# First full raw-Bass version of the fused mLSTM cross-attention and ternary-weight FFN layer, with hand-placed semaphores on all five engines

A Trainium2 kernel in raw Bass, reviewed for correctness before it was run.

## The reference

~~~python
import numpy as np
import jax
import jax.numpy as jnp
def _softmax(x, axis=-1):
    return jax.nn.softmax(x, axis=axis)
def _gelu(x):
    return jax.nn.gelu(x, approximate=True)
def _silu(x):
    return jax.nn.silu(x)
def _sigmoid(x):
    return jax.nn.sigmoid(x)
def _layernorm(x, axis=-1, eps=1e-05):
    m = jnp.mean(x, axis=axis, keepdims=True)
    v = jnp.var(x, axis=axis, keepdims=True)
    return (x - m) / jnp.sqrt(v + eps)
def _scatter_add(tgt, idx, src, axis=0):
    return tgt.at[idx].add(src)
def _segment_sum(src, seg, n):
    return jax.ops.segment_sum(src, seg, n)
kernel_name = 'mk_xattn_ffn_d1_seqx_r8_abd9f0'
def setup_inputs(seed: int=0):
    np.random.seed(seed)
    _w = jnp.asarray
    def _rec_inputs():
        import jax
        import jax.numpy as jnp
        _rk = jax.random.key(seed)
        x = -0.0002928 + 1 * jax.random.normal(jax.random.fold_in(_rk, 1), (16, 64, 256), jnp.float32)
        _lenS = 64 - jax.random.randint(jax.random.fold_in(_rk, 7), (16,), 0, max(1, 64 // 4) + 1, jnp.int32)
        _lenS2 = 64 - jax.random.randint(jax.random.fold_in(_rk, 8), (16,), 0, max(1, 64 // 4) + 1, jnp.int32)
        _ctx_2048P = jax.random.normal(jax.random.fold_in(_rk, 11), (16, 16, 256), jnp.float32)
        _ctx_2048c = jax.random.dirichlet(jax.random.fold_in(_rk, 511), 0.3 * jnp.ones((16,), jnp.float32), (16, 64))
        _ctx_2048t = jnp.einsum('bsk,bkd->bsd', _ctx_2048c, _ctx_2048P)
        _ctx_2048t = _ctx_2048t * jax.lax.rsqrt(jnp.mean(jnp.square(_ctx_2048t)) + 1e-12) * 0.953939
        ctx_2048 = -1.39393e-06 + 0.999914 * (_ctx_2048t + 0.3 * jax.random.normal(jax.random.fold_in(_rk, 611), (16, 64, 256), jnp.float32))
        return (x, ctx_2048)
    x, ctx_2048 = _rec_inputs()
    def _L0_xattn_setup():
        import jax, jax.numpy as jnp
        import numpy as np
        B, S, E, NH = (2, 128, 256, 16)
        DH = E // NH
        EPS = 1e-06
        def _mlstm_forward(q, k, v, Wi, bi, Wf, bf, ln_scale):
            b, s, e = q.shape
            nh = Wi.shape[1]
            dh = e // nh
            x = jnp.concatenate([q, k, v], axis=-1)
            ig = (x @ Wi + bi).transpose(0, 2, 1)[..., None]
            fg = (x @ Wf + bf).transpose(0, 2, 1)[..., None]
            split = lambda t: t.reshape(b, s, nh, dh).transpose(0, 2, 1, 3)
            qh, kh, vh = (split(q), split(k), split(v))
            log_f = jax.nn.log_sigmoid(fg)
            log_f_cum = jnp.concatenate([jnp.zeros((b, nh, 1, 1), q.dtype), jnp.cumsum(log_f, axis=2)], axis=2)
            fg_mat = log_f_cum - jnp.transpose(log_f_cum, (0, 1, 3, 2))
            ltr = jnp.tril(jnp.ones((s, s), dtype=bool))
            log_fg = jnp.where(ltr, fg_mat[:, :, 1:, 1:], -jnp.inf)
            log_D = log_fg + jnp.transpose(ig, (0, 1, 3, 2))
            max_log_D = jnp.max(log_D, axis=-1, keepdims=True)
            D = jnp.exp(log_D - max_log_D)
            qk = jnp.einsum('bhsd,bhtd->bhst', qh, kh) / jnp.sqrt(jnp.asarray(dh, q.dtype))
            C = qk * D
            normalizer = jnp.maximum(jnp.abs(C.sum(-1, keepdims=True)), jnp.exp(-max_log_D))
            Cn = C / (normalizer + EPS)
            h = jnp.einsum('bhst,bhtd->bhsd', Cn, vh)
            mu = h.mean(-1, keepdims=True)
            var = ((h - mu) ** 2).mean(-1, keepdims=True)
            hn = (h - mu) * jax.lax.rsqrt(var + EPS)
            hn = hn * ln_scale.reshape(1, nh, 1, dh)
            return hn.transpose(0, 2, 1, 3).reshape(b, s, e)
        key = jax.random.key(seed)
        ks = jax.random.split(key, 6)
        q = jax.random.normal(ks[0], (B, S, E), dtype=jnp.float32)
        k = jax.random.normal(ks[1], (B, S, E), dtype=jnp.float32)
        v = jax.random.normal(ks[2], (B, S, E), dtype=jnp.float32)
        Wi = jax.random.normal(ks[3], (3 * E, NH), dtype=jnp.float32) * 0.02
        bi = jax.random.normal(ks[4], (NH,), dtype=jnp.float32) * 0.1
        Wf = jax.random.normal(ks[5], (3 * E, NH), dtype=jnp.float32) * 0.02
        bf = jnp.linspace(3.0, 6.0, NH, dtype=jnp.float32)
        ln_scale = jnp.ones((E,), dtype=jnp.float32)
        return {'q': q, 'k': k, 'v': v, 'Wi': Wi, 'bi': bi, 'Wf': Wf, 'bf': bf, 'ln_scale': ln_scale}
    _L0_xattn_all = _L0_xattn_setup()
    _L0_xattn_in = {k: v for k, v in _L0_xattn_all.items() if k in ('Wi', 'bi', 'Wf', 'bf', 'ln_scale')}
    del _L0_xattn_all
    def _L0_ffn_setup():
        import jax, jax.numpy as jnp
        import numpy as np
        N_EMBD = 256
        D_FF = 4 * N_EMBD
        BATCH, SEQ = (4, 256)
        EPS = 1e-05
        def rmsnorm(x):
            return x * jax.lax.rsqrt(jnp.mean(x * x, axis=-1, keepdims=True) + 1e-06)
        def activation_quant(x):
            scale = 127.0 / jnp.clip(jnp.max(jnp.abs(x), axis=-1, keepdims=True), EPS, None)
            return jnp.clip(jnp.round(x * scale), -128, 127) / scale
        def weight_quant(w):
            scale = 1.0 / jnp.clip(jnp.mean(jnp.abs(w)), EPS, None)
            return jnp.clip(jnp.round(w * scale), -1, 1) / scale
        def bitlinear(x, w):
            xn = rmsnorm(x)
            xq = xn + jax.lax.stop_gradient(activation_quant(xn) - xn)
            wq = w + jax.lax.stop_gradient(weight_quant(w) - w)
            return jnp.einsum('bsi,oi->bso', xq, wq)
        key = jax.random.key(seed)
        k0, k1, k2, k3 = jax.random.split(key, 4)
        x = jax.random.normal(k0, (BATCH, SEQ, N_EMBD), dtype=jnp.float32)
        s_in = 1.0 / np.sqrt(N_EMBD)
        s_ff = 1.0 / np.sqrt(D_FF)
        w1 = jax.random.normal(k1, (D_FF, N_EMBD), dtype=jnp.float32) * s_in
        w2 = jax.random.normal(k2, (D_FF, N_EMBD), dtype=jnp.float32) * s_in
        w3 = jax.random.normal(k3, (N_EMBD, D_FF), dtype=jnp.float32) * s_ff
        return {'x': x, 'w1': w1, 'w2': w2, 'w3': w3}
    _L0_ffn_all = _L0_ffn_setup()
    _L0_ffn_in = {k: v for k, v in _L0_ffn_all.items() if k in ('w1', 'w2', 'w3')}
    del _L0_ffn_all
    return {'x': x, 'ctx_2048': ctx_2048, 'L0_xattn_Wi': _L0_xattn_in['Wi'], 'L0_xattn_bi': _L0_xattn_in['bi'], 'L0_xattn_Wf': _L0_xattn_in['Wf'], 'L0_xattn_bf': _L0_xattn_in['bf'], 'L0_xattn_ln_scale': _L0_xattn_in['ln_scale'], 'L0_ffn_w1': _L0_ffn_in['w1'], 'L0_ffn_w2': _L0_ffn_in['w2'], 'L0_ffn_w3': _L0_ffn_in['w3']}
def reference(x, ctx_2048, L0_xattn_Wi, L0_xattn_bi, L0_xattn_Wf, L0_xattn_bf, L0_xattn_ln_scale, L0_ffn_w1, L0_ffn_w2, L0_ffn_w3):
    import jax
    import jax.numpy as jnp
    def _L0_xattn_ref(q, k, v, Wi, bi, Wf, bf, ln_scale):
        import jax, jax.numpy as jnp
        import numpy as np
        B, S, E, NH = (2, 128, 256, 16)
        DH = E // NH
        EPS = 1e-06
        def _mlstm_forward(q, k, v, Wi, bi, Wf, bf, ln_scale):
            b, s, e = q.shape
            nh = Wi.shape[1]
            dh = e // nh
            x = jnp.concatenate([q, k, v], axis=-1)
            ig = (x @ Wi + bi).transpose(0, 2, 1)[..., None]
            fg = (x @ Wf + bf).transpose(0, 2, 1)[..., None]
            split = lambda t: t.reshape(b, s, nh, dh).transpose(0, 2, 1, 3)
            qh, kh, vh = (split(q), split(k), split(v))
            log_f = jax.nn.log_sigmoid(fg)
            log_f_cum = jnp.concatenate([jnp.zeros((b, nh, 1, 1), q.dtype), jnp.cumsum(log_f, axis=2)], axis=2)
            fg_mat = log_f_cum - jnp.transpose(log_f_cum, (0, 1, 3, 2))
            ltr = jnp.tril(jnp.ones((s, s), dtype=bool))
            log_fg = jnp.where(ltr, fg_mat[:, :, 1:, 1:], -jnp.inf)
            log_D = log_fg + jnp.transpose(ig, (0, 1, 3, 2))
            max_log_D = jnp.max(log_D, axis=-1, keepdims=True)
            D = jnp.exp(log_D - max_log_D)
            qk = jnp.einsum('bhsd,bhtd->bhst', qh, kh) / jnp.sqrt(jnp.asarray(dh, q.dtype))
            C = qk * D
            normalizer = jnp.maximum(jnp.abs(C.sum(-1, keepdims=True)), jnp.exp(-max_log_D))
            Cn = C / (normalizer + EPS)
            h = jnp.einsum('bhst,bhtd->bhsd', Cn, vh)
            mu = h.mean(-1, keepdims=True)
            var = ((h - mu) ** 2).mean(-1, keepdims=True)
            hn = (h - mu) * jax.lax.rsqrt(var + EPS)
            hn = hn * ln_scale.reshape(1, nh, 1, dh)
            return hn.transpose(0, 2, 1, 3).reshape(b, s, e)
        return _mlstm_forward(q, k, v, Wi, bi, Wf, bf, ln_scale)
    def _L0_ffn_ref(x, w1, w2, w3):
        import jax, jax.numpy as jnp
        import numpy as np
        N_EMBD = 256
        D_FF = 4 * N_EMBD
        BATCH, SEQ = (4, 256)
        EPS = 1e-05
        def rmsnorm(x):
            return x * jax.lax.rsqrt(jnp.mean(x * x, axis=-1, keepdims=True) + 1e-06)
        def activation_quant(x):
            scale = 127.0 / jnp.clip(jnp.max(jnp.abs(x), axis=-1, keepdims=True), EPS, None)
            return jnp.clip(jnp.round(x * scale), -128, 127) / scale
        def weight_quant(w):
            scale = 1.0 / jnp.clip(jnp.mean(jnp.abs(w)), EPS, None)
            return jnp.clip(jnp.round(w * scale), -1, 1) / scale
        def bitlinear(x, w):
            xn = rmsnorm(x)
            xq = xn + jax.lax.stop_gradient(activation_quant(xn) - xn)
            wq = w + jax.lax.stop_gradient(weight_quant(w) - w)
            return jnp.einsum('bsi,oi->bso', xq, wq)
        h = jax.nn.silu(bitlinear(x, w1)) * bitlinear(x, w2)
        return bitlinear(h, w3)
    x = x + _L0_xattn_ref(_layernorm(x, axis=-1), ctx_2048, ctx_2048, L0_xattn_Wi, L0_xattn_bi, L0_xattn_Wf, L0_xattn_bf, L0_xattn_ln_scale)
    x = x + _L0_ffn_ref(_layernorm(x, axis=-1), L0_ffn_w1, L0_ffn_w2, L0_ffn_w3)
    return x
_drawn_inputs = setup_inputs
def setup_inputs(seed=0):
    import zlib
    import numpy as np
    out = dict(_drawn_inputs(seed))
    spreads = {'L0_xattn_ln_scale': (1.0, 0.2)}
    factors = {'L0_xattn_bi': 64.0, 'L0_xattn_Wf': 3.445}
    for name, (base, spread) in spreads.items():
        noise = np.random.default_rng([zlib.crc32(name.encode()), seed]).standard_normal(out[name].shape)
        drawn = base * np.exp(spread * noise) if base else spread * noise
        out[name] = jnp.asarray(drawn.astype(out[name].dtype))
    for name, factor in factors.items():
        out[name] = (out[name] * factor).astype(out[name].dtype)
    return out
~~~

## The kernel

A first version; none has passed the check yet.

The kernel runs the whole layer in one launch: layernorm, gates, the decay matrix, head normalisation, the residual, and an int8-style quantised FFN with ternary weights. The decay exponent is built on TensorE from three bf16 pieces of each fp32 term plus a mask, so ScalarE only takes an exp. Values are centred over the head dimension beforehand, so the head norm needs no mean. Rounding is done by adding 1536 into fp16 or 1.5·2^23 into fp32, and large buffers are reused once their first readers are done.

~~~python
from contextlib import ExitStack
import numpy as np
import concourse.bass as bass
from concourse import bass_isa, mybir
from concourse.alu_op_type import AluOpType as ALU
F32 = mybir.dt.float32
BF16 = mybir.dt.bfloat16
F16 = mybir.dt.float16
ACT = mybir.ActivationFunctionType
X = mybir.AxisListType.X
P = 128
B, S, E = 16, 64, 256
H, DH = 16, 16
FF = 4 * E
TOK = B * S
TILES = TOK // P
BPT = P // S
JE = E // P
JF = FF // P
PAIRS = H // 2
HALF = TILES // 2
CHUNKS = 2 * PAIRS
DV = DH + 1
PR = 2 * DV
GC = 2 * H
PIECES = 3
NG = HALF * H
MROW = S
GROW = 96
NEG = -1e30
LN_EPS, HEAD_EPS, RMS_EPS, Q_EPS = 1e-5, 1e-6, 1e-6, 1e-5
QMAX = 127.0
ROUND16 = 1536.0
ROUND32 = 12582912.0
LAG = 3
def constants():
    same = (np.arange(P)[:, None] // S) == (np.arange(P)[None, :] // S)
    tri = (same & (np.arange(P)[:, None] <= np.arange(P)[None, :])).astype(np.float32)
    parity = np.stack([(np.arange(P) // DH % 2 == h) for h in range(2)], 1).astype(np.float32)
    cf = np.concatenate([np.eye(P, dtype=np.float32), tri, -tri, parity], 1)
    cb = np.zeros((P, P + S + S), np.float32)
    for h in range(2):
        cb[np.arange(S), h * S + np.arange(S)] = 1.0
        cb[MROW + h * PIECES:MROW + (h + 1) * PIECES, h * S:(h + 1) * S] = 1.0
    cb[:S, P:P + S] = np.where(np.arange(S)[None, :] < np.arange(S)[:, None], NEG, 0.0)
    cb[GROW:GROW + PIECES, P + S:] = 1.0
    return cf, cb.astype(mybir.dt.np(BF16)), np.eye(P, dtype=np.float16)
def build(nc, x, ctxT, vpair, wgate, bgate, lnw, w1T, w2T, w3T, cf, cb, ch, out):
    x_v = x.rearrange("(t p) e -> p t e", p=P)
    out_v = out.rearrange("(t p) e -> p t e", p=P)
    ctx = ExitStack()
    with ctx:
        def sb(name, shape, dt=F32):
            return ctx.enter_context(nc.sbuf_tensor(name, shape, dt))
        def sem(name):
            return ctx.enter_context(nc.semaphore(name))
        bank = [ctx.enter_context(nc.psum_tensor(f"bank{i}", [P, 512], F32)) for i in range(8)]
        bank16 = [b[:, :].bitcast(F16) for b in bank]
        xs = sb("xs", [P, TILES, E])
        kT = sb("kT", [P, JE, TOK])
        vs = sb("vs", [P, B * PAIRS, DH])
        wg = sb("wg", [P, 3 * JE, GC])
        gbias = sb("gbias", [P, GC])
        lnb = sb("lnb", [P, E])
        w1f = sb("w1f", [P, JE * FF])
        w2f = sb("w2f", [P, JE * FF])
        w3f = sb("w3f", [P, JF * E])
        cfs = sb("cfs", [P, 3 * P + 2])
        cbs = sb("cbs", [P, P + 2 * S], BF16)
        id16 = sb("id16", [P, P], F16)
        ident, tri, ntri = (cfs[:, i * P:(i + 1) * P] for i in range(3))
        parity = cfs[:, 3 * P:3 * P + 2]
        mask_lhsT = cbs[0:MROW + 2 * PIECES, 0:P]
        mask_row = cbs[0:S, P:P + S]
        ones_rhs = cbs[GROW:GROW + PIECES, P + S:P + 2 * S]
        st = sb("st", [P, TILES, 6])
        mv = sb("mv", [P, TILES, 2])
        sd = sb("sd", [P, TILES])
        rstd = sb("rstd", [P, TILES])
        q = sb("q", [P, TILES, E])
        qT = sb("qT", [P, JE, TOK])
        wkv = sb("wkv", [P, JE, GC])
        ga = sb("ga", [P, 2, TILES, H])
        nabs = sb("nabs", [P, TILES, H])
        eab = sb("eab", [P, TILES, H])
        l1p = sb("l1p", [P, TILES, H])
        lf = sb("lf", [P, TILES, H])
        gm = sb("gm", [P, 2, P])
        mx = sb("mx", [P, P])
        nfm = sb("nfm", [P, P])
        res = sb("res", [P, 2, P])
        parts = sb("parts", [P, PIECES, 2, P], BF16)
        floor = sb("floor", [P, TILES * H])
        kbd = sb("kbd", [P, JE, 2, TOK])
        vsum = sb("vsum", [P, B * PAIRS])
        vbd = sb("vbd", [P, B * PAIRS, PR])
        factors = sb("factors", [P, B * PAIRS * P], BF16)
        D = sb("D", [P, 2, 512])
        C = sb("C", [P, 2, 512])
        hs = sb("hs", [P, NG, DV])
        sq = sb("sq", [P, NG, DH])
        sm = sb("sm", [P, 10, NG])
        hn = sb("hn", [P, NG, DH])
        hl = sb("hl", [P, HALF, E])
        x1 = sb("x1", [P, TILES, E])
        ts = sb("ts", [P, 12, TILES])
        xq = sb("xq", [P, TILES, E], F16)
        xqT = sb("xqT", [P, TILES, JE * P], BF16)
        wabs = sb("wabs", [P, 6])
        wsum = sb("wsum", [P, 3])
        wall = sb("wall", [P, 3])
        wmean = sb("wmean", [P, 3])
        wscale = sb("wscale", [P, 3])
        w1q = sb("w1q", [P, JE, FF], BF16)
        w2q = sb("w2q", [P, JE, FF], BF16)
        w3q = sb("w3q", [P, JF, E], BF16)
        wtmp = vs[:, :, :].rearrange("p n d -> p (n d)")
        nhalf = sb("nhalf", [P, HALF])
        sil = D
        hb = kbd[:, :, :, :].rearrange("p a b c -> p (a b) c")
        hsq = sq[:, :, :].rearrange("p n d -> p (n d)")
        fs = sb("fs", [P, 8, TILES])
        hq = sb("hq", [P, 2, FF], F16)
        hqT = sb("hqT", [P, 2, FF], BF16)
        ob = C[:, :, 0:E]
        names = """ld_x0 ld_x1 ld_c ld_wg ld_k ld_v ld_ln ld_w1 ld_w2 ld_w3 ld_rows st_out0 st_out1
            dve_chain pool_chain act_chain var_ready sd_ready q_ready qT_ready kbd_ready
            wkv_ready gates_ready nabs_ready l1p_ready lf_ready gF_ready parts_ready nfm_ready
            nfmT_ready floor_ready vzero_ready vbd_ready mask_ready
            L_ready D_ready qk_ready C_ready cv_done h_evac sq_ready w_ready sw_ready hn_ready
            hl_ready z_ready ra_ready xq_ready xT_ready xqT_ready c_ready
            wabs_ready wmean_ready wscale_ready wq_ready
            up_done sil_ready h_ready am_ready ss_ready rn_ready qs_ready hq_ready hT_ready
            hqT_ready down_done out_ready""".split()
        s = {n: sem(n) for n in names}
        block = ctx.enter_context(nc.Block())
        def pairs_of(c):
            bh = c // PAIRS
            for tl in range(HALF):
                for b2 in range(BPT):
                    yield tl, b2, bh * HALF + tl
        @block.sync
        def _(sp):
            sp.dma_start(xs[:, 0:HALF, :], x_v[:, 0:HALF, :]).then_inc(s["ld_x0"], 16)
            sp.dma_start(xs[:, HALF:, :], x_v[:, HALF:, :]).then_inc(s["ld_x1"], 16)
            sp.dma_start(wg[:, :, :], wgate.rearrange("(j p) g -> p j g", p=P)).then_inc(s["ld_wg"], 16)
            sp.dma_start(gbias[:, :], bgate.partition_broadcast(P)).then_inc(s["ld_wg"], 16)
            sp.dma_start(vs[:, :, :], vpair.rearrange("p (n d) -> p n d", d=DH)).then_inc(s["ld_v"], 16)
            sp.dma_start(lnb[:, :], lnw.partition_broadcast(P)).then_inc(s["ld_ln"], 16)
            sp.dma_start(id16[:, :], ch).then_inc(s["ld_ln"], 16)
            for wf, wT, name in ((w1f, w1T, "ld_w1"), (w2f, w2T, "ld_w2"), (w3f, w3T, "ld_w3")):
                j = wT.shape[0] // P
                sp.dma_start(wf[:, :].rearrange("p (j n) -> p j n", j=j),
                             wT.rearrange("(j p) n -> p j n", p=P)).then_inc(s[name], 16)
            sp.wait_ge(s["parts_ready"], 1)
            for p in range(PIECES):
                for h in range(2):
                    row = MROW + h * PIECES + p
                    sp.dma_start(factors[row:row + 1, 0:TILES * PAIRS * P].rearrange("o (i c) -> o i c", c=P),
                                 parts[h::2, p, 1, :]).then_inc(s["ld_rows"], 16)
                    dst = factors[GROW + p:GROW + p + 1, :].rearrange("o (i b h t) -> o i b h t", b=BPT, h=2, t=S)
                    sp.dma_start(dst[:, :, :, h, :],
                                 parts[h::2, p, 0, :].rearrange("i (b t) -> i b t", b=BPT)
                                 ).then_inc(s["ld_rows"], 16)
            for t in range(TILES):
                sp.wait_ge(s["out_ready"], t + 1)
                sp.dma_start(out_v[:, t, :], ob[:, t % 2, :]).then_inc(s[f"st_out{t % 2}"], 16)
            for i in range(2):
                sp.wait_ge(s[f"st_out{i}"], 16 * TILES // 2)
        @block.gpsimd
        def _(pool):
            chain = [0]
            def link(ins):
                chain[0] += 1
                ins.then_inc(s["pool_chain"], 1)
                pool.wait_ge(s["pool_chain"], chain[0])
            g = nc.gpsimd
            link(g.memset(vbd[:, :, :], 0.0))
            link(g.memset(nhalf[:, :], -0.5))
            for h in range(2):
                g.memset(vbd[h * S:(h + 1) * S, :, h * DV + DH], 1.0).then_inc(s["vzero_ready"], 1)
                pool.wait_ge(s["vzero_ready"], h + 1)
            pool.wait_ge(s["ld_wg"], 32)
            g.tensor_tensor(wkv[:, :, :], wg[:, JE:2 * JE, :], wg[:, 2 * JE:, :], ALU.add).then_inc(s["wkv_ready"], 1)
            pool.wait_ge(s["wabs_ready"], 6)
            link(g.tensor_tensor(wsum[:, :], wabs[:, 0:6:2], wabs[:, 1:6:2], ALU.add))
            link(g.partition_all_reduce(wall[:, :], wsum[:, :], P, bass_isa.ReduceOp.add))
            g.tensor_scalar(wmean[:, :], wall[:, :], 1.0 / (E * FF), Q_EPS, ALU.mult, ALU.max
                            ).then_inc(s["wmean_ready"], 1)
            pool.wait_ge(s["wscale_ready"], 1)
            pool.wait_ge(s["vbd_ready"], 2)
            for n, (wf, wq) in enumerate(((w1f, w1q), (w2f, w2q), (w3f, w3q))):
                link(g.tensor_scalar(wtmp, wf[:, :], wscale[:, n:n + 1], ROUND32, ALU.mult, ALU.add))
                link(g.tensor_scalar(wtmp, wtmp, ROUND32 + 1, ROUND32 - 1, ALU.min, ALU.max))
                g.tensor_scalar(wq[:, :, :].rearrange("p a b -> p (a b)"), wtmp, 1.0, -ROUND32,
                                ALU.mult, ALU.add).then_inc(s["wq_ready"], 1)
                pool.wait_ge(s["wq_ready"], n + 1)
            pool.wait_ge(s["ld_ln"], 32)
            for bh in range(2):
                pool.wait_ge(s["hn_ready"], bh + 1)
                hv = hn[:, :, :].rearrange("p (t h) d -> p t (h d)", t=HALF)
                g.tensor_tensor(hl[:, :, :], hv, lnb[:, :].unsqueeze(1).to_broadcast([P, HALF, E]), ALU.mult
                                ).then_inc(s["hl_ready"], 1)
                pool.wait_ge(s["z_ready"], bh + 1)
                g.tensor_tensor(ts[:, 2, bh * HALF:(bh + 1) * HALF], ts[:, 1, bh * HALF:(bh + 1) * HALF],
                                nhalf[:, :], ALU.pow).then_inc(s["ra_ready"], 1)
                if bh == 0:
                    continue
            for t in range(TILES):
                pool.wait_ge(s["ss_ready"], t + 1)
                pool.wait_ge(s["c_ready"], t // HALF + 1)
                link(g.tensor_scalar(fs[:, 1, t:t + 1], fs[:, 0, t:t + 1], ts[:, 9, t:t + 1], RMS_EPS,
                                     ALU.mult, ALU.add))
                link(g.tensor_tensor(fs[:, 2, t:t + 1], fs[:, 1, t:t + 1], nhalf[:, 0:1], ALU.pow))
                g.tensor_tensor(fs[:, 3, t:t + 1], fs[:, 2, t:t + 1], ts[:, 8, t:t + 1], ALU.mult
                                ).then_inc(s["rn_ready"], 1)
        @block.scalar
        def _(act):
            a = nc.scalar
            act.dma_start(cfs[:, :], cf).then_inc(s["ld_c"], 16)
            act.dma_start(cbs[:, :], cb).then_inc(s["ld_c"], 16)
            act.dma_start(kT[:, :, :], ctxT.rearrange("(j p) n -> p j n", p=P)).then_inc(s["ld_k"], 16)
            def make_kbd(j, h):
                a.activation(kbd[:, j, h, :], kT[:, j, :], ACT.Copy, scale=parity[:, h:h + 1]
                             ).then_inc(s["kbd_ready"], 1)
            def evacuate_qT(k):
                act.wait_ge(s["qT_ready"], k + 1)
                a.activation(qT[:, :, 2 * k * P:2 * (k + 1) * P].rearrange("p j (u c) -> p j u c", u=2),
                             bank[k][:, :].rearrange("p (u j c) -> p j u c", u=2, j=JE), ACT.Copy
                             ).then_inc(s["q_ready"], 1)
            for half in range(2):
                act.wait_ge(s["var_ready"], half + 1)
                a.activation(sd[:, half * HALF:(half + 1) * HALF], sd[:, half * HALF:(half + 1) * HALF], ACT.Sqrt
                             ).then_inc(s["sd_ready"], 1)
            act.wait_ge(s["ld_k"], 16)
            act.wait_ge(s["ld_c"], 32)
            make_kbd(0, 0)
            evacuate_qT(0)
            make_kbd(0, 1)
            evacuate_qT(1)
            make_kbd(1, 0)
            evacuate_qT(2)
            evacuate_qT(3)
            make_kbd(1, 1)
            act.wait_ge(s["nabs_ready"], 1)
            a.activation(eab[:, :, :], nabs[:, :, :], ACT.Exp).then_inc(s["act_chain"], 1)
            act.wait_ge(s["act_chain"], 1)
            a.activation(l1p[:, :, :], eab[:, :, :], ACT.Ln, bias=1.0).then_inc(s["l1p_ready"], 1)
            def weight_sum(i):
                n, half = i // 2, i % 2
                wf = (w1f, w2f, w3f)[n]
                if half == 0:
                    act.wait_ge(s[("ld_w1", "ld_w2", "ld_w3")[n]], 16)
                if i:
                    act.wait_ge(s["wabs_ready"], i)
                w = wf.shape[1] // 2
                a.activation(sq[:, :, :].rearrange("p n d -> p (n d)"), wf[:, half * w:(half + 1) * w], ACT.Abs,
                             accum_out=wabs[:, i:i + 1]).then_inc(s["wabs_ready"], 1)
            def evacuate_heads(bh):
                act.wait_ge(s["cv_done"], PAIRS * (bh + 1))
                if bh:
                    act.wait_ge(s["hn_ready"], bh)
                for tl in range(HALF):
                    a.activation(hs[:, tl * H:(tl + 1) * H, :].rearrange("p n d -> p (n d)"),
                                 bank[4 + tl][:, 0:H * DV], ACT.Copy).then_inc(s["h_evac"], 1)
            def square_heads(bh):
                act.wait_ge(s["h_evac"], HALF * (bh + 1))
                if bh == 0:
                    act.wait_ge(s["wabs_ready"], 6)
                a.activation(sq[:, :, :], hs[:, :, 0:DH], ACT.Square).then_inc(s["sq_ready"], 1)
            def sqrt_heads(bh):
                act.wait_ge(s["w_ready"], bh + 1)
                a.activation(sm[:, 7, :], sm[:, 6, :], ACT.Sqrt).then_inc(s["sw_ready"], 1)
            for c in range(CHUNKS):
                act.wait_ge(s["L_ready"], c + 1)
                if c >= 2:
                    act.wait_ge(s["C_ready"], c - 1)
                a.activation(D[:, c % 2, :], bank[c % 2][:, :], ACT.Exp).then_inc(s["D_ready"], 1)
                if c == 0:
                    act.wait_ge(s["nfmT_ready"], 1)
                    a.activation(floor[:, :], bank[6][:, 0:P], ACT.Exp).then_inc(s["floor_ready"], 1)
                if 1 <= c <= 6:
                    weight_sum(c - 1)
                if c == PAIRS:
                    evacuate_heads(0)
                    square_heads(0)
                if c == PAIRS + 2:
                    sqrt_heads(0)
            evacuate_heads(1)
            square_heads(1)
            sqrt_heads(1)
            def quantise_h(t):
                act.wait_ge(s["qs_ready"], t + 1)
                if t >= 2:
                    act.wait_ge(s["hT_ready"], t - 1)
                a.activation(hq[:, t % 2, :], hb[:, t % 4, :], ACT.Copy, bias=ROUND16, scale=fs[:, 6, t:t + 1]
                             ).then_inc(s["hq_ready"], 1)
            for i in range(TILES + LAG - 1):
                if i >= 2:
                    quantise_h(i - 2)
                if i < TILES:
                    act.wait_ge(s["c_ready"], i // HALF + 1)
                    for f in range(2):
                        act.wait_ge(s["up_done"], 2 * i + f + 1)
                        a.activation(sil[:, f, :], bank[2 * f][:, :], ACT.Silu, scale=ts[:, 7, i:i + 1]
                                     ).then_inc(s["sil_ready"], 1)
                    act.wait_ge(s["h_ready"], 2 * i + 2)
                    if i:
                        act.wait_ge(s["ss_ready"], i)
                    a.activation(hsq, hb[:, i % 4, :], ACT.Square, accum_out=fs[:, 0, i:i + 1]
                                 ).then_inc(s["ss_ready"], 1)
        @block.vector
        def _(dve):
            chain = [0]
            def link(ins):
                chain[0] += 1
                ins.then_inc(s["dve_chain"], 1)
                dve.wait_ge(s["dve_chain"], chain[0])
            v = nc.vector
            for half in range(2):
                dve.wait_ge(s[f"ld_x{half}"], 16)
                tiles = range(half * HALF, (half + 1) * HALF)
                for t in tiles:
                    last = v.bn_stats(st[:, t, :], xs[:, t, :])
                link(last)
                for t in tiles:
                    last = v.bn_aggr(mv[:, t, :], st[:, t, :])
                link(last)
                v.tensor_scalar(sd[:, half * HALF:(half + 1) * HALF], mv[:, half * HALF:(half + 1) * HALF, 1],
                                LN_EPS, None, ALU.add).then_inc(s["var_ready"], 1)
            for half in range(2):
                dve.wait_ge(s["sd_ready"], half + 1)
                link(v.reciprocal(rstd[:, half * HALF:(half + 1) * HALF], sd[:, half * HALF:(half + 1) * HALF]))
                for t in range(half * HALF, (half + 1) * HALF):
                    v.tensor_scalar(q[:, t, :], xs[:, t, :], mv[:, t, 0:1], rstd[:, t:t + 1],
                                    ALU.subtract, ALU.mult).then_inc(s["xq_ready"], 1)
            dve.wait_ge(s["ld_c"], 32)
            v.tensor_copy(factors[0:S, 0:TILES * PAIRS * P].rearrange("p (n c) -> p n c", c=S),
                          mask_row.unsqueeze(1).to_broadcast([S, TILES * PAIRS * BPT, S])
                          ).then_inc(s["mask_ready"], 1)
            dve.wait_ge(s["ld_v"], 16)
            dve.wait_ge(s["vzero_ready"], 2)
            link(v.tensor_reduce(vsum[:, :], vs[:, :, :], X, ALU.add))
            link(v.tensor_scalar(vsum[:, :], vsum[:, :], 1.0 / DH, None, ALU.mult))
            for h in range(2):
                r = slice(h * S, (h + 1) * S)
                v.tensor_tensor(vbd[r, :, h * DV:h * DV + DH], vs[r, :, :],
                                vsum[r, :].unsqueeze(2).to_broadcast([S, B * PAIRS, DH]), ALU.subtract
                                ).then_inc(s["vbd_ready"], 1)
            dve.wait_ge(s["gates_ready"], 1)
            dve.wait_ge(s["ld_wg"], 32)
            for n in range(2):
                last = v.tensor_tensor(ga[:, n, :, :],
                                       bank[4][:, 0:TILES * GC].rearrange("p (t g) -> p t g", g=GC)[:, :, n * H:(n + 1) * H],
                                       gbias[:, n * H:(n + 1) * H].unsqueeze(1).to_broadcast([P, TILES, H]), ALU.add)
            link(last)
            fg = ga[:, 1, :, :]
            v.scalar_tensor_tensor(out=nabs[:, :, :], in0=fg, scalar=-1.0, in1=fg, op0=ALU.mult, op1=ALU.min
                                   ).then_inc(s["nabs_ready"], 1)
            dve.wait_ge(s["l1p_ready"], 1)
            v.scalar_tensor_tensor(out=lf[:, :, :], in0=fg, scalar=0.0, in1=l1p[:, :, :], op0=ALU.min,
                                   op1=ALU.subtract).then_inc(s["lf_ready"], 1)
            dve.wait_ge(s["gF_ready"], 1)
            link(v.tensor_copy(gm[:, 0, :], bank[5][:, 0:P]))
            for b in range(BPT):
                c = slice(b * S, (b + 1) * S)
                last = v.tensor_tensor_scan(mx[:, c], gm[:, 0, c], gm[:, 0, c], -3e38, ALU.max, ALU.max)
            link(last)
            v.scalar_tensor_tensor(out=nfm[:, :], in0=bank[5][:, P:2 * P], scalar=-1.0, in1=mx[:, :],
                                   op0=ALU.mult, op1=ALU.subtract).then_inc(s["nfm_ready"], 1)
            link(v.tensor_scalar(gm[:, 1, :], mx[:, :], -1.0, None, ALU.mult))
            link(v.tensor_copy(parts[:, 0, :, :], gm[:, :, :]))
            link(v.tensor_tensor(res[:, :, :], gm[:, :, :], parts[:, 0, :, :], ALU.subtract))
            link(v.tensor_copy(parts[:, 1, :, :], res[:, :, :]))
            v.tensor_tensor(parts[:, 2, :, :], res[:, :, :], parts[:, 1, :, :], ALU.subtract
                            ).then_inc(s["parts_ready"], 1)
            def normaliser(bh):
                dve.wait_ge(s["h_evac"], HALF * (bh + 1))
                dve.wait_ge(s["floor_ready"], 1)
                link(v.scalar_tensor_tensor(out=sm[:, 0, :], in0=hs[:, :, DH], scalar=-1.0, in1=hs[:, :, DH],
                                            op0=ALU.mult, op1=ALU.max))
                link(v.scalar_tensor_tensor(out=sm[:, 1, :], in0=sm[:, 0, :], scalar=DH ** -0.5,
                                            in1=floor[:, bh * NG:(bh + 1) * NG], op0=ALU.mult, op1=ALU.max))
                link(v.tensor_scalar(sm[:, 2, :], sm[:, 1, :], HEAD_EPS, DH ** 0.5, ALU.add, ALU.mult))
                link(v.reciprocal(sm[:, 3, :], sm[:, 2, :]))
                link(v.tensor_tensor(sm[:, 4, :], sm[:, 3, :], sm[:, 3, :], ALU.mult))
                dve.wait_ge(s["sq_ready"], bh + 1)
                link(v.tensor_reduce(sm[:, 5, :], sq[:, :, :], X, ALU.add))
                link(v.tensor_tensor(sm[:, 5, :], sm[:, 5, :], sm[:, 4, :], ALU.mult))
                v.tensor_scalar(sm[:, 6, :], sm[:, 5, :], 1.0 / DH, HEAD_EPS, ALU.mult, ALU.add
                                ).then_inc(s["w_ready"], 1)
            def head_norm(bh):
                dve.wait_ge(s["sw_ready"], bh + 1)
                link(v.reciprocal(sm[:, 8, :], sm[:, 7, :]))
                link(v.tensor_tensor(sm[:, 9, :], sm[:, 8, :], sm[:, 3, :], ALU.mult))
                if bh:
                    dve.wait_ge(s["hl_ready"], bh)
                v.tensor_tensor(hn[:, :, :], hs[:, :, 0:DH], sm[:, 9, :].unsqueeze(2).to_broadcast([P, NG, DH]),
                                ALU.mult).then_inc(s["hn_ready"], 1)
            def residual(bh):
                ht = slice(bh * HALF, (bh + 1) * HALF)
                dve.wait_ge(s["hl_ready"], bh + 1)
                link(v.tensor_tensor(x1[:, ht, :], hl[:, :, :], xs[:, ht, :], ALU.add))
                for t in range(bh * HALF, (bh + 1) * HALF):
                    last = v.bn_stats(st[:, t, :], x1[:, t, :])
                link(last)
                for t in range(bh * HALF, (bh + 1) * HALF):
                    last = v.bn_aggr(mv[:, t, :], st[:, t, :])
                link(last)
                v.tensor_scalar(ts[:, 1, ht], mv[:, ht, 1], 1.0 + RMS_EPS, RMS_EPS * LN_EPS, ALU.mult, ALU.add
                                ).then_inc(s["z_ready"], 1)
                for t in range(bh * HALF, (bh + 1) * HALF):
                    last = v.tensor_scalar(q[:, t, :], x1[:, t, :], mv[:, t, 0:1], None, ALU.subtract)
                link(last)
                link(v.tensor_reduce(ts[:, 0, ht], q[:, ht, :], X, ALU.max, apply_absolute_value=True))
            def quantise_x(bh):
                ht = slice(bh * HALF, (bh + 1) * HALF)
                dve.wait_ge(s["ra_ready"], bh + 1)
                link(v.tensor_tensor(ts[:, 3, ht], ts[:, 0, ht], ts[:, 2, ht], ALU.mult))
                link(v.tensor_scalar(ts[:, 4, ht], ts[:, 3, ht], Q_EPS, None, ALU.max))
                link(v.reciprocal(ts[:, 5, ht], ts[:, 4, ht]))
                link(v.scalar_tensor_tensor(out=ts[:, 6, ht], in0=ts[:, 5, ht], scalar=QMAX, in1=ts[:, 2, ht],
                                            op0=ALU.mult, op1=ALU.mult))
                for t in range(bh * HALF, (bh + 1) * HALF):
                    last = v.tensor_scalar(xq[:, t, :], q[:, t, :], ts[:, 6, t:t + 1], ROUND16, ALU.mult, ALU.add)
                last.then_inc(s["xT_ready"], 1)
                dve.wait_ge(s["wmean_ready"], 1)
                v.tensor_scalar(ts[:, 7, ht], ts[:, 4, ht], wmean[:, 0:1], 1.0 / QMAX, ALU.mult, ALU.mult)
                link(v.tensor_scalar(ts[:, 8, ht], ts[:, 4, ht], wmean[:, 1:2], 1.0 / QMAX, ALU.mult, ALU.mult))
                v.scalar_tensor_tensor(out=ts[:, 9, ht], in0=ts[:, 8, ht], scalar=1.0 / FF, in1=ts[:, 8, ht],
                                       op0=ALU.mult, op1=ALU.mult).then_inc(s["c_ready"], 1)
            def evacuate_xT(bh):
                dve.wait_ge(s["xqT_ready"], 2 * bh + 1)
                bk = bank16[0] if bh == 0 else bank16[5]
                v.tensor_scalar(xqT[:, bh * HALF:(bh + 1) * HALF, :].rearrange("p t c -> p (t c)"), bk,
                                ROUND16, None, ALU.subtract).then_inc(s["xqT_ready"], 1)
            for c in range(CHUNKS):
                dve.wait_ge(s["D_ready"], c + 1)
                dve.wait_ge(s["qk_ready"], c + 1)
                if c >= 2:
                    dve.wait_ge(s["cv_done"], c - 1)
                v.tensor_tensor(C[:, c % 2, :], bank[2 + c % 2][:, :], D[:, c % 2, :], ALU.mult
                                ).then_inc(s["C_ready"], 1)
                if c == PAIRS - 1:
                    dve.wait_ge(s["wmean_ready"], 1)
                    v.reciprocal(wscale[:, :], wmean[:, :]).then_inc(s["wscale_ready"], 1)
                if c == PAIRS + 1:
                    normaliser(0)
                if c == PAIRS + 3:
                    head_norm(0)
                if c == PAIRS + 5:
                    residual(0)
                if c == PAIRS + 6:
                    quantise_x(0)
            evacuate_xT(0)
            normaliser(1)
            head_norm(1)
            def scales(t):
                dve.wait_ge(s["rn_ready"], t + 1)
                link(v.tensor_scalar(fs[:, 5, t:t + 1], fs[:, 4, t:t + 1], fs[:, 3, t:t + 1], Q_EPS,
                                     ALU.mult, ALU.max))
                link(v.reciprocal(fs[:, 7, t:t + 1], fs[:, 5, t:t + 1]))
                v.tensor_scalar(fs[:, 6, t:t + 1], fs[:, 7, t:t + 1], fs[:, 3, t:t + 1], QMAX,
                                ALU.mult, ALU.mult).then_inc(s["qs_ready"], 1)
                link(v.tensor_scalar(ts[:, 10, t:t + 1], fs[:, 5, t:t + 1], wmean[:, 2:3], 1.0 / QMAX,
                                     ALU.mult, ALU.mult))
            for i in range(TILES + LAG):
                t = i - LAG
                if t >= 0:
                    dve.wait_ge(s["hT_ready"], t + 1)
                    if t >= 2:
                        dve.wait_ge(s["down_done"], t - 1)
                    v.tensor_scalar(hqT[:, t % 2, :], bank16[(4, 6)[t % 2]], ROUND16, None, ALU.subtract
                                    ).then_inc(s["hqT_ready"], 1)
                if i < TILES:
                    if i >= 4:
                        dve.wait_ge(s["hq_ready"], i - 3)
                    for f in range(2):
                        dve.wait_ge(s["sil_ready"], 2 * i + f + 1)
                        v.tensor_tensor(hb[:, i % 4, f * 512:(f + 1) * 512], bank[2 * f + 1][:, :], sil[:, f, :],
                                        ALU.mult).then_inc(s["h_ready"], 1)
                    dve.wait_ge(s["h_ready"], 2 * i + 2)
                    link(v.tensor_reduce(fs[:, 4, i:i + 1], hb[:, i % 4, :], X, ALU.max, apply_absolute_value=True))
                if i == 0:
                    residual(1)
                if i == 1:
                    quantise_x(1)
                if i == 2:
                    evacuate_xT(1)
                if 1 <= i <= TILES:
                    scales(i - 1)
                if t >= 0:
                    dve.wait_ge(s["down_done"], t + 1)
                    if t >= 2:
                        dve.wait_ge(s[f"st_out{t % 2}"], 16 * (t // 2))
                    v.scalar_tensor_tensor(out=ob[:, t % 2, :], in0=bank[7][:, 0:E], scalar=ts[:, 10, t:t + 1],
                                           in1=x1[:, t, :], op0=ALU.mult, op1=ALU.add).then_inc(s["out_ready"], 1)
        @block.tensor
        def _(pe):
            mm, tr = nc.tensor.matmul, nc.tensor.transpose
            pe.wait_ge(s["ld_k"], 16)
            pe.wait_ge(s["wkv_ready"], 1)
            for t in range(TILES):
                for j in range(JE):
                    mm(bank[4][:, t * GC:(t + 1) * GC], kT[:, j, t * P:(t + 1) * P], wkv[:, j, :],
                       start=(t == 0 and j == 0), stop=False, skip_group_check=True)
            pe.wait_ge(s["ld_c"], 32)
            for t in range(TILES):
                pe.wait_ge(s["xq_ready"], t + 1)
                for j in range(JE):
                    o = (t % 2) * JE * P + j * P
                    last = tr(bank[t // 2][:, o:o + P], q[:, t, j * P:(j + 1) * P], ident)
                if t % 2:
                    last.then_inc(s["qT_ready"], 1)
            pe.wait_ge(s["ld_wg"], 32)
            for t in range(TILES):
                pe.wait_ge(s["q_ready"], t // 2 + 1)
                for j in range(JE):
                    last = mm(bank[4][:, t * GC:(t + 1) * GC], qT[:, j, t * P:(t + 1) * P], wg[:, j, :],
                              start=False, stop=(t == TILES - 1 and j == JE - 1), skip_group_check=True)
            last.then_inc(s["gates_ready"], 1)
            def scores(c):
                if c >= 2:
                    pe.wait_ge(s["C_ready"], c - 1)
                hp = c % PAIRS
                j, r = hp // 4, 32 * (hp % 4)
                for n, (tl, b2, tile) in enumerate(pairs_of(c)):
                    tok = slice(tile * P + b2 * S, tile * P + (b2 + 1) * S)
                    for h in range(2):
                        last = mm(bank[2 + c % 2][h * S:(h + 1) * S, n * S:(n + 1) * S], kbd[r:r + 32, j, h, tok],
                                  qT[r:r + 32, j, tok], start=True, stop=True)
                last.then_inc(s["qk_ready"], 1)
            def log_decay(c):
                if c >= 2:
                    pe.wait_ge(s["D_ready"], c - 1)
                hp, bh = c % PAIRS, c // PAIRS
                cols = factors[0:MROW + 2 * PIECES, 0:TILES * PAIRS * P].rearrange(
                    "p (t h c) -> p t h c", t=TILES, h=PAIRS)
                mm(bank[c % 2][:, :].rearrange("p (t c) -> p t c", t=HALF), mask_lhsT,
                   cols[:, bh * HALF:(bh + 1) * HALF, hp, :], start=True, stop=False, skip_group_check=True)
                for n, (tl, b2, tile) in enumerate(pairs_of(c)):
                    k = ((tile * PAIRS + hp) * BPT + b2) * P
                    last = mm(bank[c % 2][:, n * S:(n + 1) * S], factors[GROW:GROW + PIECES, k:k + P], ones_rhs,
                              start=False, stop=(n == HALF * BPT - 1), skip_group_check=True)
                last.then_inc(s["L_ready"], 1)
            def weighted_values(c):
                pe.wait_ge(s["C_ready"], c + 1)
                hp = c % PAIRS
                for n, (tl, b2, tile) in enumerate(pairs_of(c)):
                    if c >= PAIRS and b2 == 0 and c == PAIRS:
                        pe.wait_ge(s["h_evac"], tl + 1)
                    vcol = (tile * BPT + b2) * PAIRS + hp
                    last = mm(bank[4 + tl][b2 * S:(b2 + 1) * S, hp * PR:(hp + 1) * PR], C[:, c % 2, n * S:(n + 1) * S],
                              vbd[:, vcol, :], start=True, stop=True)
                last.then_inc(s["cv_done"], 1)
            pe.wait_ge(s["kbd_ready"], 2 * JE)
            scores(0)
            pe.wait_ge(s["lf_ready"], 1)
            mm(bank[5][:, 0:P], ga[:, 0, :, :], ident, start=True, stop=False, skip_group_check=True)
            mm(bank[5][:, 0:P], lf[:, :, :], ntri, start=False, stop=True, skip_group_check=True)
            mm(bank[5][:, P:2 * P], lf[:, :, :], tri, start=True, stop=True, skip_group_check=True
               ).then_inc(s["gF_ready"], 1)
            scores(1)
            pe.wait_ge(s["nfm_ready"], 1)
            tr(bank[6][:, 0:P], nfm[:, :], ident).then_inc(s["nfmT_ready"], 1)
            pe.wait_ge(s["ld_rows"], 16 * 4 * PIECES)
            pe.wait_ge(s["mask_ready"], 1)
            log_decay(0)
            pe.wait_ge(s["vbd_ready"], 2)
            for c in range(CHUNKS):
                if c + 1 < CHUNKS:
                    log_decay(c + 1)
                if c + 1 >= 2 and c + 1 < CHUNKS:
                    scores(c + 1)
                if c == 0:
                    pe.wait_ge(s["floor_ready"], 1)
                weighted_values(c)
            def transpose_x(bh):
                pe.wait_ge(s["xT_ready"], bh + 1)
                bk = bank16[0] if bh == 0 else bank16[5]
                if bh == 0:
                    pe.wait_ge(s["D_ready"], CHUNKS)
                    pe.wait_ge(s["ld_ln"], 32)
                else:
                    pe.wait_ge(s["h_evac"], 2 * HALF)
                for t in range(HALF):
                    for j in range(JE):
                        o = (t * JE + j) * P
                        last = tr(bk[:, o:o + P], xq[:, bh * HALF + t, j * P:(j + 1) * P], id16[:, :])
                last.then_inc(s["xqT_ready"], 1)
            transpose_x(0)
            for i in range(TILES + LAG):
                t = i - LAG
                if t >= 0:
                    pe.wait_ge(s["hq_ready"], t + 1)
                    if t < 2:
                        pe.wait_ge(s["h_evac"], 2 * HALF)
                    else:
                        pe.wait_ge(s["hqT_ready"], t - 1)
                    for k in range(JF):
                        last = tr(bank16[(4, 6)[t % 2]][:, k * P:(k + 1) * P], hq[:, t % 2, k * P:(k + 1) * P], id16[:, :])
                    last.then_inc(s["hT_ready"], 1)
                if i < TILES:
                    if i % HALF == 0:
                        pe.wait_ge(s["xqT_ready"], 2 * (i // HALF) + 2)
                    for f in range(2):
                        if i == 0:
                            pe.wait_ge(s["C_ready"], CHUNKS)
                            pe.wait_ge(s["wq_ready"], 2)
                        else:
                            pe.wait_ge(s["h_ready"], 2 * (i - 1) + f + 1)
                        for n, w in enumerate((w1q, w2q)):
                            for j in range(JE):
                                last = mm(bank[2 * f + n][:, :], xqT[:, i, j * P:(j + 1) * P],
                                          w[:, j, f * 512:(f + 1) * 512], start=(j == 0), stop=(j == JE - 1))
                        last.then_inc(s["up_done"], 1)
                if i == 2:
                    transpose_x(1)
                if t >= 0:
                    pe.wait_ge(s["hqT_ready"], t + 1)
                    if t == 0:
                        pe.wait_ge(s["wq_ready"], 3)
                    else:
                        pe.wait_ge(s["out_ready"], t)
                    for k in range(JF):
                        last = mm(bank[7][:, 0:E], hqT[:, t % 2, k * P:(k + 1) * P], w3q[:, k, :],
                                  start=(k == 0), stop=(k == JF - 1))
                    last.then_inc(s["down_done"], 1)
def kernel(x, ctx_2048, L0_xattn_Wi, L0_xattn_bi, L0_xattn_Wf, L0_xattn_bf, L0_xattn_ln_scale,
           L0_ffn_w1, L0_ffn_w2, L0_ffn_w3):
    import concourse.bacc as bacc
    from concourse.bass_utils import run_bass_kernel_spmd
    x, c = np.asarray(x), np.asarray(ctx_2048)
    cf, cb, ch = constants()
    arrays = {
        "x": x.reshape(TOK, E),
        "ctxT": c.reshape(TOK, E).T,
        "vpair": c.reshape(B, S, PAIRS, 2, DH).transpose(3, 1, 0, 2, 4).reshape(P, B * PAIRS * DH),
        "wgate": np.concatenate([np.asarray(L0_xattn_Wi), np.asarray(L0_xattn_Wf)], 1),
        "bgate": np.concatenate([np.asarray(L0_xattn_bi), np.asarray(L0_xattn_bf)]),
        "lnw": np.asarray(L0_xattn_ln_scale),
        "w1T": np.asarray(L0_ffn_w1).T,
        "w2T": np.asarray(L0_ffn_w2).T,
        "w3T": np.asarray(L0_ffn_w3).T,
        "cf": cf, "cb": cb, "ch": ch,
    }
    arrays = {n: np.ascontiguousarray(a) for n, a in arrays.items()}
    nc = bacc.Bacc("TRN2", target_bir_lowering=False, num_devices=1)
    args = [nc.dram_tensor(n, a.shape, mybir.dt.from_np(a.dtype), kind="ExternalInput").ap()
            for n, a in arrays.items()]
    out = nc.dram_tensor("out", (TOK, E), F32, kind="ExternalOutput").ap()
    build(nc, *args, out)
    r = run_bass_kernel_spmd(nc, [arrays], core_ids=[0])
    return r.results[0]["out"].reshape(B, S, E)
~~~

## The check

The check is the build for the chip, then a run in the instruction-level simulator with its race detector on. The run must end, and the outputs must be finite and agree with the reference within bounds. The ways it can end:

A. it passes
B. a data race: two accesses to the same memory (SBUF, PSUM or DRAM) that nothing orders, a PSUM bank conflict among them
C. a semaphore race: a wait that different increments can meet, or an increment or clear that is not ordered with a wait and can change what the wait sees
D. deadlock or hang: instructions wait on each other for ever, whether the build finds the cycle, the simulator stops, or the run times out
E. NaN or inf turns up in an output or on the way
F. wrong values: finite, but they differ from the reference by more than the check allows
G. a read of memory that was never written or still holds another tile's data, or an access out of bounds
H. the build refuses the kernel: no space, an operand or instruction that the hardware rules do not allow, or a check of the builder such as low-precision accumulation
I. the chip stops the program with an error

## The review, before the run

**Space.** The SBUF tensors sum to about 210.6 KB per partition; the largest are `factors` 32 KiB, `vbd` 17 KiB and `kbd` 16 KiB. About 208 KiB (212,992 B) is usable, so it fits with roughly 2 KB spare. The eight `bank` tensors fill PSUM exactly. There are 67 semaphores.

**Aliases.**
- `wtmp` over `vs`: Pool waits `vbd_ready` 2, after DVE's last read of `vs`. Safe.
- `hb` over `kbd`: the first write follows `sil_ready`, hence `up_done`, hence every `scores` matmul on the in-order PE. Safe.
- `sil = D`: PE waits `C_ready` 16 before the first up matmul. Safe.
- `ob` over `C`: written after `down_done`, later than the last `weighted_values`. Safe.
- `sq` as scratch: guarded by `wabs_ready` 6, by `hn_ready` before the second half, and by `ss_ready` in the FFN. Safe.

**PSUM banks.**
- Bank 4 gates: one `start` clears the bank, later columns overwrite on clear bits, and the `qT` pass accumulates. Correct.
- `log_decay` opens the whole bank with the K=70 matmul, then adds eight K=3 matmuls. Correct.
- Banks 4–7 are rewritten at c=8 only after `h_evac` reaches tl+1.
- Bank 6 is freed by `floor_ready`. Bank 0 is freed by `D_ready` 16, then by `xqT_ready` 2. Bank 5 is freed by `h_evac` 8.
- FFN banks 0–3 are refilled after `h_ready` 2(i-1)+f+1, which implies both the Silu read and the multiply read.

**Counts.**
- `ld_rows`: 12 DMAs × 16 = 192 = `16 * 4 * PIECES`.
- `ld_c`, `ld_wg` and `ld_ln` are always waited at the full 32.
- `kbd_ready` reaches 4.
- `xqT_ready` is incremented by both PE and DVE, but strictly in turn (1, 2, 3, 4), each behind a wait.
- `st_out0` and `st_out1` never have two stores in flight on one semaphore.

**Deadlock.** The FFN pipeline was walked from i=0 to 10. `scales(t)` runs at DVE i=t+1, `quantise_h(t)` at ACT i=t+2, and the transpose at PE i=t+3. `transpose_x(1)` at PE i=2 needs `xT_ready` 2, which DVE gives at i=1. Pool's `z_ready` 2 comes from `residual(1)` at i=0. In the chunk loop, ACT's stop at c=8 needs only `cv_done` 8, already issued. No cycle was found.

**Same-engine hazards.** Each dependent DVE and Pool pair passes through `link` or a named semaphore. ACT's eab→l1p, hs→sq and repeated `sq` writes all wait as well.

**Layout.**
- `parts[h::2]` gives i = tile·8+hp, matching both `factors` layouts.
- Mask rows 0–63 are written by `tensor_copy`; rows 64–69 and 96–98 by DMA. Rows 70–95 are never read, so no NaN enters.
- `vbd` columns (h, d, one) match `hs[n, 17]`.

**Numerics.**
- max log D = F + running max of (ig − F), as in the reference.
- Scaling by 4 in `sm[:, 2, :]` absorbs 1/sqrt(dh).
- z = v(1+1e-6)+1e-11 equals layernorm followed by rmsnorm.
- 1536±127 stays in fp16's unit-spacing range, so rounding is exact.
- Masked exponents near −1e30 give zero. `floor` peaks near exp(20), which is finite.

**Least trust.** What remains is builder acceptance.
- `scores` with r=96 and `factors[GROW:GROW + PIECES, k:k + P]` start PE operands at partition 96 without naming a tile position. The Trainium skill's "TensorE: Matmul & The Clock Gate" lists 96 as a valid row position, but a stricter builder assertion is possible.
- The row DMAs into rows 64–69 pair a `[1, 64, 128]` destination with a `[64, 128]` source. This works if size-one dimensions are ignored.
- `ga[:, 0, :, :]` is a 3-D stationary operand.
- `ALU.pow` in a Pool `tensor_tensor`, and `ACT.Copy` with an immediate bias of 1536, depend on operand support.

Nothing shown forbids any of these, and the ordering and mathematics hold.

Chances: A 50%, B 6%, C 2%, D 4%, E 2%, F 8%, G 2%, H 24%, I 2%.

Forecast: A

## The result

The version passed the check.

## Why

The check passed, and no earlier try or run with a part left out is shown. The reasons below come from reading the code; every slip named is not run.

**Chunk pipeline.** Banks 0/1 and `D`, banks 2/3 and `C` are each double-buffered by chunk parity, and each refill waits for the reader two chunks back.
- `log_decay` waits `D_ready` at c-1.
- `scores` waits `C_ready` at c-1.
- The exp waits `C_ready` at c-1.
- The product waits `cv_done` at c-1.

These waits overlap. In PE program order `log_decay(c)` and `scores(c)` come after `weighted_values(c - 2)`, which already waits `C_ready` at c-1, so a threshold one lower in `log_decay`, `scores` or the exp would not by itself open an overwrite (read from the code, not run).

**Banks 4 to 7 between halves.** At c = 8 the PE waits `pe.wait_ge(s["h_evac"], tl + 1)` before its first write to each bank. ScalarE's evacuation waits for `cv_done` 8. Without the PE wait, the second half could write banks that ScalarE had not finished reading, since ScalarE starts the evacuation after the exp of chunk 8.

**Accumulation bits.** In bank 5, both matmuls into columns 0:P come before the `start=True` matmul into P:2P. The Trainium skill's page "PSUM — Partial Sum Buffer" says such a start clears the bits of the whole bank in the quadrants it writes. Placed between the other two matmuls, it would make the `ntri` matmul overwrite the input gate instead of adding to it. Bank 4 has one start for all tiles, so later columns first overwrite and then accumulate.

**Exponent.** The max of log D is F plus the running max of (ig − F). F of the query therefore cancels, and only ig − F of the key and the negated running max remain. Each is sent as three bf16 pieces, about 24 bits, times 1.0 into fp32. A single bf16 piece would lose most of those bits inside an exp.

**Rounding.** 1536 ± 127 lies between 1024 and 2048, where fp16 spacing is 1, so storing `xq` and `hq` rounds to an integer. Subtracting 1536 gives integers up to 127, which bf16 holds exactly. The weights use 12582912 in fp32, are clipped one either side, and become exact ternary bf16.

**FFN pipeline.** ScalarE loops over `range(TILES + LAG - 1)`, ten trips, so `quantise_h(i - 2)` covers tiles 0 to 7. With `LAG = 2` it would make nine trips, tile 7 would never be quantised, and the PE would wait for `hq_ready` 8 for ever. `sil` is safe across trips because ScalarE waits `h_ready` 2i+2 before it ends a trip.

**Shared semaphores.** `xqT_ready` is raised by PE and DVE in turn. The PE waits for 2 at i = 0, before `transpose_x(1)` raises it to 3. Semaphores that count several loads in flight are waited only at their full total, such as 192 for `ld_rows`.

**Space and aliases.** SBUF comes to 210,592 bytes per partition, about 2.4 KB under 208 KiB. That relies on, among others, `wtmp` (8 KiB), `hb` (16 KiB) and `sil` (4 KiB) reusing dead buffers; `ob` (2 KiB) reuses one too, but alone would still have fitted. One more 4 KiB tensor would pass that limit.

**Operand forms.** The pass shows that this builder and simulator accept the PE operands at partition 96, the `[1, 64, 128]` row DMA destinations, `ALU.pow` on Pool and `ACT.Copy` with bias 1536.

**Not settled.** The numeric margin to the bounds is not shown. Nor is how many values sit near a rounding tie, where a last-bit difference changes an integer. Which waits are strictly needed, and which are implied by others, was not tested.

## On a chip

The skill page "ScalarE: Activation LUTs" reports table errors on silicon, up to 165 ULP for exp and 58 ULP for sqrt over [1,2); nothing shown says whether the simulator reproduces them, or how Silu behaves here. A small difference before the 1536 rounding could move a quantised value by one step, so agreement on a chip remains open (not run).

## The review in hindsight

The forecast was right. It was decided by pairing the aliased buffers and reused banks it listed with a wait, then walking the FFN stages (`scales(t)` at i=t+1, `quantise_h(t)` at t+2, transpose at t+3), and finding neither a cycle nor an uncovered reuse. Leaving the doubt on operand acceptance was fair, since nothing in the code could close it; the run did.

One step is loosely worded: "ACT's stop at c=8 needs only `cv_done` 8, already issued." In PE order, trip 7 runs `log_decay(8)`, `scores(8)`, then `weighted_values(7)`. ScalarE can pass `L_ready` 9 and reach the stop before that last step has been issued. The stop still clears: `weighted_values(7)` needs `C_ready` 8, and DVE raises that from `D_ready` 8, `qk_ready` 8 and `cv_done` 6 before it waits for `wmean_ready`. The conclusion stands, but that chain should have been written out.

The review also did not state what protects `sil` between FFN trips. The `h_ready` wait at 2i+2 in the ScalarE loop covers it, and so does the PE's `h_ready` wait before it refills the banks, since each Silu follows `up_done`.

## What to carry to other kernels

In a hand-synchronised kernel, list each reused buffer or bank with its last reader, and find the wait that covers that reader, including reuse from one loop trip to the next. When engines run staggered loops, check that each loop's trip count reaches the last tile of every stage. When two groups share a PSUM bank and a quadrant of it, confirm that no start in that quadrant falls between the matmuls of an open group. When a semaphore counts several loads in flight, wait only for the full total.
